# A change to a kernel

A Trainium2 kernel in raw Bass. Each change is traced through the code before it is run; then its result is given, and at the end why.

## The inputs

The reference program's inputs, by name, type and shape:

~~~text
x: float32 [6250, 256]
src: int32 [100000]
dst: int32 [100000]
edge_weight: float32 [100000]
L0_mix_W_qk: float32 [2, 256, 256]
L0_mix_b_qk: float32 [2, 256]
L0_mix_W_v: float32 [256, 256]
L0_mix_b_v: float32 [256]
L0_mix_gamma: float32 [256]
L0_mix_beta: float32 [256]
L0_ffn_gamma: float32 [256]
L0_ffn_beta: float32 [256]
L0_ffn_Wr: float32 [256, 8]
L0_ffn_br: float32 [8]
L0_ffn_W1: float32 [8, 256, 512]
L0_ffn_b1: float32 [8, 512]
L0_ffn_W2: float32 [8, 512, 256]
L0_ffn_b2: float32 [8, 256]
~~~

## The kernel

This version passes the check below. Parts that the changes do not touch are left out, as marked.

~~~python
from contextlib import ExitStack
import concourse.bass as bass
from concourse import mybir
F32 = mybir.dt.float32
BF16 = mybir.dt.bfloat16
I32 = mybir.dt.int32
U32 = mybir.dt.uint32
ALU = mybir.AluOpType
ACT = mybir.ActivationFunctionType
AX_X = mybir.AxisListType.X
P = 128
PI = 3.141592653589793
MAGIC = 12582912.0
TURN_HI = 6.28125
TURN_MID = 0.0019350051879882812
TURN_LO = 2.0 * PI - TURN_HI - TURN_MID
def gnn_layer(nc, x, src, dst, edge_weight, W_qk, b_qk, W_v, b_v, bn_gamma, bn_beta,
              gamma, beta, Wr, br, W1, b1, W2, b2, out):
    N, D = x.shape
    NE = src.shape[0]
    NX, _, H = W1.shape
    KB = D // P
    NT = (N + P - 1) // P
# ... lines 24 to 26 left out
    EP = 125
    EL = NE // EP
# ... lines 29 to 32 left out
    G = 4
# ... lines 34 to 37 left out
    GRP = 4 * P
# ... lines 39 to 45 left out
    DC = D + 2 * NX + 2
    AVG = D + 2 * NX
# ... lines 48 to 52 left out
    with ctx:
        def sb(name, shape, dt=F32):
            return ctx.enter_context(nc.sbuf_tensor(name, shape, dt))
# ... lines 56 to 90 left out
        prep = Carve(R3)
        i_f, j_f, g_i, g_j, cnt, incl, theta, turn = [prep(EL, parts=EP) for _ in range(8)]
        i_raw, j_raw = incl.bitcast(I32), cnt.bitcast(I32)
# ... lines 94 to 101 stand in the diff
        chunk = Carve(R1)
# ... lines 103 to 110 left out
        tb16 = chunk(G, dt=BF16)
# ... lines 112 to 132 left out
        wk, wv, Pacc, wq, wqT, bn = [soft(KB, D) for _ in range(6)]
        bvB = soft(D)
        addrow = Pacc.rearrange("p k d -> p (k d)")[:, 0:DC]
        addhi = Pacc.rearrange("p k d -> p (k d)")[:, DC:DC + DC // 2].bitcast(BF16)
        turned0 = soft(KB, D)
# ... lines 138 to 143 stand in the diff
        xm = [moe(DM) for _ in range(2)]
# ... lines 145 to 151 left out
        ident = sb("ident", [P, P])
        identb = sb("identb", [P, P], BF16)
        tri = sb("tri", [P, P])
        trib = sb("trib", [P, P], BF16)
        ones = sb("ones", [P, P])
# ... lines 157 to 166 left out
        seen = sb("seen", [P, 2, G])
        found = sb("found", [P, 3, G])
        Mrot = sb("Mrot", [P, KB, D])
        comb = sb("comb", [P, KB, DC])
        small = sb("small", [P, 16])
        bq_c = sb("bq_c", [P, KB])
        bk_c = sb("bk_c", [P, KB])
        bng_c = sb("bng_c", [P, KB])
        bnb_c = sb("bnb_c", [P, KB])
        gam_c = sb("gam_c", [P, KB])
        bet_c = sb("bet_c", [P, KB])
        wr_s = sb("wr_s", [P, KB, NX])
        wrg = sb("wrg", [P, KB, NX])
        add_c = sb("add_c", [P, KB])
        stdv = sb("stdv", [P, NT])
        brB = sb("brB", [P, NX])
        b1c = sb("b1c", [P, NX, H // P])
        addparts = sb("addparts", [96, DC], BF16)
# ... lines 185 to 195 left out
        ssum = sb("ssum", [P, KB])
        rsum = sb("rsum", [P, KB])
        n_groups_i = sb("n_groups_i", [1, 1], I32)
# ... lines 199 to 204 stand in the diff
        raw = sb("raw", [P, 2, 4, NX])
# ... lines 206 to 238 left out
        bank = [twin_banks[i // 2][:, 512 * (i % 2):512 * (i % 2) + 512] for i in range(8)]
# ... lines 240 to 243 left out
        TB, apV, misc = bank[4], bank[5], bank[7]
        apM = [bank[6][:, 0:D], bank[5][:, D:2 * D]]
        S = {}
        for n in ("const consts tables edges keys_loaded wload xld0a xld0b xld1 xld2 xld3 xld4 xld5 xld_tail sines cnt_ready poff_ready counts_own dve act pool pe recs_out ends_in "
                  "xn_ready xT_psum xT_done keys_psum ebias_ready exp_done exT_psum exT_done "
                  "mix_psum mix_acc LT_psum o1_psum W_done o2_psum Y_done Jt_own V_psum V_done M_psum M_done "
                  "blk_seen rows_in pos_seen recs_in sought_next found_own flds_own flds_ready TB_psum marks_ready Lready B_own B_ready GT_psum GT_done Rt_ready ST_ready Y_ready D_psum D_done "
                  "incl_out ends_out rec_out rstd_ready stats_own setup_dve ngroups combT_ok comb_pe comb_dve parts_own setup_own wrg_ok x2_psum x2_done "
                  "std_need squared std_done scl_ready z_ready msk_ready rank_psum slot_ready "
# ... lines 253 to 259 stand in the diff
            return nc.Fori(lo, hi, engines=bass.OrderedEngineSet([eng.engine]), head_slot={eng.engine: 0})
        def chain(eng, s):
            n = [0]
            def link(ins):
                n[0] += 1
                ins.then_inc(s, 1)
                eng.wait_ge(s, n[0])
            link.n = n
            return link
# ... lines 269 to 271 left out
        def settle(eng):
            eng.sem_inc(S["dve_settled"] if eng is nc.vector else S["pool_settled"], 1)
        def bcast_row(ap, n):
            return ap.rearrange("(a n) -> a n", a=1).broadcast_to([P, n])
        sub, v1, v2, v3, lim, isj, sg, twin, dj, tgt, oth, cs, co, csb, cob, single, lastw = [fld[:, i, :] for i in range(17)]
# ... lines 277 to 282 stand in the diff
            return v.rearrange("p (a d) -> p a d", a=1).broadcast_to([v.shape[0], nt, v.shape[1]])
        def half_of(q, h):
            return 2 * q - 1 + h if q else 0
        def group(q):
# ... lines 287 to 293 stand in the diff
        def _(sp):
# ... lines 295 to 297 left out
            for half, part in enumerate("ab"):
                sp.dma_start(x_all[:, 4 * half:4 * half + 4, :], xg_src[:, 4 * half:4 * half + 4, :]).then_inc(S["xld0" + part], 16)
# ... lines 300 to 308 left out
            for dstt, s in ((bq_c, b_qk[0]), (bng_c, bn_gamma), (bnb_c, bn_beta), (gam_c, gamma), (bet_c, beta)):
                with nc.allow_non_contiguous_dma(reason="one column of a small vector"):
                    sp.dma_start(dstt[:, :], s.rearrange("(k p) -> p k", p=P)).then_inc(S["wload"], 16)
            for dstt, s, n in ((bvB, b_v, D), (brB, br, NX)):
                sp.dma_start(dstt[:, :], bcast_row(s, n)).then_inc(S["wload"], 16)
            with nc.allow_non_contiguous_dma(reason="one column of a small vector"):
                sp.dma_start(b1c[:, :, :].rearrange("p e c -> p (e c)"), b1.rearrange("e (c p) -> p (e c)", p=P)).then_inc(S["b1_loaded"], 16)
            sp.wait_ge(S["recs_out"], 1)
            with nc.allow_non_contiguous_dma(reason="four words per partition"):
                sp.dma_start(ends_d, incl.rearrange("p (c l) -> p c l", l=BL)[:, :, BL - 1]).then_inc(S["ends_out"], 16)
            sp.dma_start(incl_out, incl[:, :]).then_inc(S["incl_out"], 16)
            sp.wait_ge(S["ends_out"], 16)
            sp.wait_ge(S["xn_ready"], 3)
            sp.dma_start(ends, ends_d.rearrange("a b -> (a b)").rearrange("(o n) -> o n", o=1).broadcast_to([P, NB])).then_inc(S["ends_in"], 16)
            sp.wait_ge(S["sines"], 2)
# ... lines 324 to 330 stand in the diff
                if e:
# ... lines 332 to 378 left out
        def _(pool):
# ... lines 380 to 407 left out
            link(nc.gpsimd.affine_select(out=tri[:, :], in_=tri[:, :], compare_op=ALU.is_ge, fill=1.0,
                                         base=0, pattern=[[-1, P]], channel_multiplier=1))
# ... lines 410 to 430 left out
            TSp(cnt, incl, -1.0, 2.0, ALU.mult, ALU.add).then_inc(S["cnt_ready"], 1)
# ... lines 432 to 435 left out
            link(TTp(g_j, i_f, j_f, ALU.subtract))
            link(TSp(rec[:, :, 7], g_j, 0.0, None, ALU.is_equal))
            part_turn = i_f
# ... lines 439 to 444 stand in the diff
            link(TSp(turn, theta, 0.0, None, ALU.max))
            link(TSp(part_turn, theta, 0.0, None, ALU.min))
# ... lines 447 to 456 stand in the diff
                settle(pool)
            def gather_blocks(k):
# ... lines 459 to 463 left out
                nc.gpsimd.tensor_copy(idx[:, 0, :], found[:, 1, :]).then_inc(S["idx_set"], 1)
                pool.wait_ge(S["idx_set"], k * 2 + 1)
                settle(pool)
                TSp(sought[:, :], sought[:, :], float(CAP * G), None, ALU.add).then_inc(S["sought_next"], 1)
# ... lines 468 to 485 left out
            def fields(k):
# ... lines 487 to 516 left out
                nc.gpsimd.tensor_copy(tb16, tgt).then_inc(S["flds_ready"], 1)
# ... lines 518 to 525 left out
            pool.wait_ge(S["xn_ready"], NG12 + 1)
            nc.gpsimd.memset(Bmat[:, :, :], 0.0)
            nc.gpsimd.memset(Jt[:, :, :], 0.0)
            nc.gpsimd.memset(keep[:, :, :], 1.0)
# ... lines 530 to 542 stand in the diff
                    out=send_d, out_offset=bass.IndirectOffsetOnAxis(ap=slot_all[0:r, t, c:c + 1], axis=0),
                    in_=row_all[0:r, t, :], in_offset=None).then_inc(S["next_sent" if c else "top_sent"], 16)
            for q in range(NG12 + 1):
# ... lines 546 to 596 left out
        def _(act):
# ... lines 598 to 602 left out
            def deviations(i):
                act.wait_ge(S["xstats_ok"], i + 1)
                t0, t1 = BATCH[i]
                nc.scalar.activation(stdv[:, t0:t1], mv[:, t0:t1, 1], ACT.Sqrt, bias=eps).then_inc(S["act"], 1)
            def norm_rows(q, b, W=GRP):
                nt, r = (W + P - 1) // P, W % P or P
                at_least(act, S["mix_psum"], q - 2)
                for t in range(nt):
                    tt = q * 4 + t
                    last = nc.scalar.activation(xng[b][0:r, t, :], x_all[0:r, bass.ds(tt, 1), :].rearrange("p a d -> p (a d)"), ACT.Identity,
                                                bias=nmr[0:r, bass.ds(tt, 1)], scale=rstd[0:r, bass.ds(tt, 1)])
                last.then_inc(S["xn_ready"], 1)
            def search(k, gs):
                at_least(act, S["sought_next"], k)
                for g in gs:
                    last = nc.scalar.activation(junk[:, g, :], ends, ACT.Sign, bias=sought[:, g:g + 1], scale=-1.0,
                                                accum_out=seen[:, 0, g:g + 1])
                if gs[-1] == G - 1:
                    last.then_inc(S["blk_seen"], 1)
            def search_in(k, gs):
                act.wait_ge(S["rows_in"], k * (16 * G) + 16 * G)
                for g in gs:
                    last = nc.scalar.activation(rows[:, g, :], rows[:, g, :], ACT.Sign, bias=sought_in[:, g:g + 1], scale=-1.0,
                                                accum_out=seen[:, 1, g:g + 1])
                if gs[-1] == G - 1:
                    last.then_inc(S["pos_seen"], 1)
            def turned_in(q, W=GRP):
                act.wait_ge(S["xT_psum"], q + 1)
                for kb in range(KB):
                    last = nc.scalar.activation(xnT[:, kb, bass.ds(q * GRP, W)], bank[kb][:, 0:W], ACT.Copy)
                last.then_inc(S["xT_done"], 1)
            def exps(q, W=GRP):
# ... lines 635 to 637 left out
                for kb in range(KB):
                    last = nc.scalar.activation(ex[:, kb, 0:W], bank[2 + kb][:, 0:W], ACT.Exp,
                                                bias=ebias[:, kb:kb + 1], accum_out=gsum[:, kb:kb + 1])
                last.then_inc(S["exp_done"], 1)
            def mix_step(q, b):
                norm_rows(q + 2, (b + 2) % 3, TAIL if isinstance(q, int) and q + 2 == NG12 else GRP)
                turned_in(q + 2, TAIL if isinstance(q, int) and q + 2 == NG12 else GRP)
# ... lines 645 to 669 stand in the diff
                if q == 4:
                    act.wait_ge(S["angles_ok"], 1)
# ... lines 672 to 686 stand in the diff
                act.wait_ge(S["V_psum"], k * G + (g + 1))
                nc.scalar.activation(Vs[:, :], apV[:, 0:D], ACT.Copy).then_inc(S["V_done"], 1)
            def moved_GT(k):
                for h in range(2):
                    act.wait_ge(S["GT_psum"], k * 2 + (h + 1))
                    nc.scalar.activation(GT[:, 2 * h:2 * h + 2, :], gb[h], ACT.Copy).then_inc(S["GT_done"], 1)
            def better(k, lv):
# ... lines 694 to 697 left out
                for hf in range(2):
                    act.wait_ge(S["o2_psum"], k * NEWT + (2 * lv + hf + 1))
                    nc.scalar.activation(into[0:P - d, 2 * hf:2 * hf + 2, d:P], o2[hf][0:P - d, :, d:P], ACT.Copy).then_inc(S["Y_done"], 1)
            def inverse_so_far(k):
                act.wait_ge(S["Y_done"], k * NEWT + (2 * LEVELS))
                nc.scalar.activation(Jt[:, :, :], Yt[:, :, :], ACT.Copy).then_inc(S["Jt_own"], 1)
            def last_writes(k):
                act.wait_ge(S["Rt_ready"], k + 1)
                act.wait_ge(S["M_psum"], k * (2 * G) + 2 * G)
# ... lines 707 to 714 stand in the diff
            with loop(act, 0, n) as k:
                moved_GT(k)
                search_in(k + 2, (0, 1))
# ... lines 718 to 727 left out
                apply_v(k, 3)
                better(k, 4)
                inverse_so_far(k)
# ... lines 731 to 738 stand in the diff
                dev = row_all[0:r, at:at + nt, DEV]
                for t in range(at, at + nt):
                    last = nc.scalar.activation(squares[0:r, t - at, :], row_all[0:r, t, 0:D], ACT.Square, bias=row_all[0:r, t, MEAN:MEAN + 1], scale=-1.0,
# ... lines 742 to 744 left out
                nc.scalar.activation(dev, dev, ACT.Sqrt, bias=eps_sq[0:r, :], scale=(1.0 + EPS) / D).then_inc(S["std_done"], 1)
# ... lines 746 to 762 left out
            def moe_in(i, b):
                act.wait_ge(S["xmT_psum"], i + 1)
                for kb in range(KB):
                    last = nc.scalar.activation(xmT[b][:, kb * P:(kb + 1) * P], bank[b][:, kb * P:(kb + 1) * P], ACT.Identity,
                                                bias=bet_c[:, kb:kb + 1], scale=gam_c[:, kb:kb + 1])
# ... lines 768 to 794 left out
        def _(dve):
            link = chain(dve, S["dve"])
            TT, TS, STT = nc.vector.tensor_tensor, nc.vector.tensor_scalar, nc.vector.scalar_tensor_tensor
# ... lines 798 to 800 left out
            def row_stats(loaded, lo, hi):
                dve.wait_ge(S[loaded], 16)
                for t in range(lo, hi):
                    last = nc.vector.bn_stats(stats[:, t, :], x_all[:, t, :])
                own(last)
                for t in range(lo, hi):
                    last = nc.vector.bn_aggr(mv[:, t, :], stats[:, t, :])
                return last
# ... lines 809 to 812 left out
            def scales(i):
                dve.wait_ge(S["act"], i + 1)
                t0, t1 = BATCH[i]
                own(nc.vector.reciprocal(rstd[:, t0:t1], stdv[:, t0:t1]))
# ... lines 817 to 826 stand in the diff
            base = link.n[0]
            PERM = 5
            def maxima(q, W=GRP):
# ... lines 830 to 836 left out
                TT(new_m[:, :], run_m[:, :], grp_m[:, :], ALU.max).then_inc(S["dve"], 1)
# ... lines 838 to 855 left out
            def weighted_sum(q):
                dve.wait_ge(S["mix_psum"], q + 1)
                for kb in range(KB):
                    last = STT(Pacc[:, kb, :], Pacc[:, kb, :], alpha2[:, kb:kb + 1], bank[6][:, kb * D:(kb + 1) * D],
                               ALU.mult, ALU.add)
                last.then_inc(S["mix_acc"], 1)
            def mix_step(q, b):
                const = isinstance(q, int)
                if not const or q > 0:
                    weighted_sum(q - 1)
                turned_exps(q, TAIL if const and q == NG12 else GRP)
                if not const or q + 1 <= NG12:
# ... lines 868 to 890 stand in the diff
                        mix_step(k * 3 + (b + 1), (b + 1) % 3)
            dve.wait_ge(S["counts_own"], 1)
            TS(small[0:1, 1:2], total[0:1, :], CAP * G / 2 - 0.5, 1.0 / (CAP * G), ALU.add, ALU.mult).then_inc(S["counts_own"], 1)
            dve.wait_ge(S["counts_own"], 2)
            TS(small[0:1, 1:2], small[0:1, 1:2], MAGIC, None, ALU.add).then_inc(S["counts_own"], 1)
            dve.wait_ge(S["counts_own"], 3)
            TS(small[0:1, 1:2], small[0:1, 1:2], -MAGIC, 1.0, ALU.add, ALU.max).then_inc(S["counts_own"], 1)
# ... lines 898 to 911 stand in the diff
                    last = STT(slotmask[:, g, :], col0[:, 0:P], lim[:, g:g + 1], col1[:, :], ALU.is_lt, ALU.mult)
                done(k, 1, last)
# ... lines 914 to 920 stand in the diff
# ... lines 921 to 938 left out
            def find_last(k):
                dve.wait_ge(S["D_psum"], k + 1)
                STT(lastw, misc[:, G * KB:G * KB + G], 0.0, single, ALU.is_equal, ALU.mult).then_inc(S["swap_ready"], 1)
# ... lines 942 to 951 left out
                nc.vector.tensor_copy(last16, lastw).then_inc(S["swapped"], 1)
# ... lines 953 to 967 left out
            def rows_read(k):
# ... lines 969 to 973 left out
                last.then_inc(S["B_ready"], 1)
            def apply_m(k, g):
                for kb in range(KB):
                    dve.wait_ge(S["M_psum"], k * (2 * G) + (2 * g + kb + 1))
                    last = STT(Mrot[:, kb, :], Mrot[:, kb, :], keep[:, g, kb:kb + 1], apM[kb], ALU.mult, ALU.add)
                last.then_inc(S["M_done"], 1)
            def kept(k):
                dve.wait_ge(S["M_done"], k * G + (G + 1))
# ... lines 982 to 1062 stand in the diff
                swap(k)
# ... lines 1064 to 1082 left out
                build_L(k1)
# ... lines 1084 to 1104 stand in the diff
            xl(nc.vector.memset(row_all[:, :, D:DM], 0.0))
# ... lines 1106 to 1275 left out
        def _(pe):
# ... lines 1277 to 1310 left out
            def mix_step(q, b):
                const = isinstance(q, int)
                turn_exps(q, TAIL if const and q == NG12 else GRP)
                if not const or q + 1 <= NG12:
                    keys(q + 1, TAIL if const and q + 1 == NG12 else GRP)
                if not const or q + 2 <= NG12:
                    turn_in(q + 2, (b + 2) % 3, TAIL if const and q + 2 == NG12 else GRP)
                weigh(q, b, TAIL if const and q == NG12 else GRP)
            turn_in(0, 0)
            pe.wait_ge(S["keys_loaded"], 32)
            keys(0)
# ... lines 1322 to 1343 stand in the diff
                pe.wait_ge(S["M_done"], k * G + (g + 1))
                pe.wait_ge(S["GT_done"], k * 2 + (g // 2 + 1))
                for kb in range(KB):
                    last = mm(apV[:, 0:D], GT[:, g, kb * P:(kb + 1) * P], Mrot[:, kb, :], start=(kb == 0), stop=(kb == KB - 1))
                last.then_inc(S["V_psum"], 1)
            def apply_m(k, g):
                pe.wait_ge(S["V_done"], k * G + (g + 1))
                if g == 0:
                    pe.wait_ge(S["GT_done"], k * 2 + 2)
                    pe.wait_ge(S["ST_ready"], k + 1)
                for rb in range(KB):
                    mm(apM[rb], STm[:, g, rb * P:(rb + 1) * P], Vs[:, :], start=True, stop=True).then_inc(S["M_psum"], 1)
            def turn_L(k):
                pe.wait_ge(S["Lready"], k + 1)
                for g in range(G):
                    last = tr(TB[:, g * P:(g + 1) * P], LmI[:, g, :], ident[:, :])
                last.then_inc(S["LT_psum"], 1)
# ... lines 1361 to 1392 left out
            def better(k, lv):
                for hf in range(2):
# ... lines 1395 to 1397 left out
                    d = reach(lv)
# ... lines 1399 to 1447 stand in the diff
                residual(k, 0)
# ... lines 1449 to 1468 left out
                count_later(k + 1)
# ... lines 1470 to 1489 stand in the diff
                j = half_of(q, h)
# ... lines 1491 to 1583 left out
~~~

## The check

Each version is built for the chip and then run in the instruction-level simulator with its race detector on. The run must end, and the outputs must be finite and agree with the reference within bounds. A version can fail by a data race, a semaphore race, a deadlock, NaN or inf, wrong values, a read of memory that it has not written, or a refusal by the build. The simulator fills memory that was never written with NaN and refuses most reads of bytes that still belong to an earlier tile.

## Change 1, to the kernel above

~~~diff
--- before.py
+++ after.py
@@ -94,8 +94,6 @@
         rec = prep(EL, REC, parts=EP)
         ex = prep(KB, GRP)
         exT = prep(4, D)
-        PT = prep(KB, D)
-        lam = prep(KB, D)
         stats = prep(NT, 6)
         w1s = R3[:, 0:NX * KB * H].rearrange("p (e k h) -> p e k h", e=NX, k=KB)
         w2s = R3[:, NX * KB * H:].rearrange("p (e k d) -> p e k d", e=NX, k=H // P)
@@ -138,6 +136,7 @@
         late = Carve(R4)
         xt = [late(4, D) for _ in range(2)]
         squares = late(4, D)
+        PT, lam = [squares[:, 2 * i:2 * i + 2, :] for i in range(2)]
         moe = Carve(R2)
         b2B = moe(NX, D)
         w1c = [moe(KB, H) for _ in range(2)]
@@ -199,6 +198,7 @@
         total = sb("total", [P, 1])
         poff = sb("poff", [P, 1])
         mvl = sb("mvl", [P, KB, 2])
+        lamstats = sb("lamstats", [P, KB, 6])
         csum = sb("csum", [P, KB])
         scl = sb("scl", [P, 2, 4])
         shift = sb("shift", [P, 2, 4])
@@ -253,7 +253,7 @@
                   "w_loaded bias_loaded ends_ready pads0 pads1 zeros_out entry_ready entry_psum tiles_ready top_sent next_sent gates_ok xt0 xt1 xm0 xm1 dest_ready back_own "
                   "xmT_psum xmT_done w1_own b1_loaded h_psum hT_done y_psum y_done ysc0 ysc1 "
                   "first0 first1 mixed u_done v_own t_done wexp_need wexp_done x_own r_own t_own "
-                  "scan_ok angles_ok xstats_ok pn_ok pT_ok lamstats_ok bn_ok dve_settled pool_settled idx_set empty_group swap_ready swapped").split():
+                  "scan_ok angles_ok xstats_ok pn_ok pT_ok lamstats_ok bn_ok hits_own M_ready comb_moved addrow_ok addparts_ok parts_made dve_settled pool_settled idx_set empty_group swap_ready swapped").split():
             S[n] = sem("s_" + n)
         block = ctx.enter_context(nc.Block())
         def loop(eng, lo, hi):
@@ -277,6 +277,8 @@
         posA, posB = pos[:, 0, :], pos[:, 1, :]
         c_t, c_o, c_cs, c_co, c_last = [cur[:, i, :] for i in range(5)]
         PERF = 7
+        def spread_into(k):
+            return misc if isinstance(k, int) else TB
         def reach(lv):
             return 2 << lv
         def over_tiles(v, nt):
@@ -287,7 +289,7 @@
             return (4, P) if q else (1, TAIL)
         def first_tile(q):
             return 4 * (q - 1) if q else FULL
-        BATCH = ((0, 4), (4, 8), (8, 24), (24, 40), (40, NT))
+        BATCH = ((0, 4), (4, 16), (16, 32), (32, NT))
         NG12 = FULL // 4
         xg_src = x[0:FULL * P, :].rearrange("(t p) d -> p t d", p=P)
         @block.sync
@@ -324,7 +326,7 @@
             sp.dma_start(rec_d.rearrange("(p l) r -> p (l r)", p=EP), rec.rearrange("p l r -> p (l r)")).then_inc(S["rec_out"], 16)
             sp.wait_ge(S["rec_out"], 16)
             sp.wait_ge(S["incl_out"], 16)
-            sp.wait_ge(S["bn_ok"], 1)
+            sp.wait_ge(S["mix_acc"], NG12 + 1)
             sp.wait_ge(S["recs_in"], 2 * 16 * G)
             sp.wait_ge(S["rows_in"], 3 * 16 * G)
             for e in range(NX):
@@ -439,6 +441,11 @@
             link(TSp(turn, theta, 1.0 / (2 * PI), MAGIC, ALU.mult, ALU.add))
             link(TSp(turn, turn, -MAGIC, None, ALU.add))
             for part in (TURN_HI, TURN_MID, TURN_LO):
+                if part == TURN_MID:
+                    pool.wait_ge(S["scan_ok"], 1)
+                    pool.wait_ge(S["poff_ready"], 1)
+                    link(TSp(incl, incl, poff[0:EP, :], None, ALU.add))
+                    TTp(rec[:, :, 5], incl, cnt, ALU.subtract).then_inc(S["recs_out"], 1)
                 link(TSp(part_turn, turn, -part, None, ALU.mult))
                 link(TTp(theta, theta, part_turn, ALU.add))
             link(TSp(theta, theta, 3.1415925, -3.1415925, ALU.min, ALU.max))
@@ -447,10 +454,6 @@
             link(TTp(turn, turn, part_turn, ALU.subtract))
             link(TSp(turn, turn, -1.0, PI / 2, ALU.mult, ALU.add))
             pool.sem_inc(S["angles_ok"], 1)
-            pool.wait_ge(S["scan_ok"], 1)
-            pool.wait_ge(S["poff_ready"], 1)
-            link(TSp(incl, incl, poff[0:EP, :], None, ALU.add))
-            TTp(rec[:, :, 5], incl, cnt, ALU.subtract).then_inc(S["recs_out"], 1)
             def found_by(k, i, last):
                 last.then_inc(S["found_own"], 1)
                 pool.wait_ge(S["found_own"], k * 4 + i)
@@ -530,13 +533,27 @@
             nc.gpsimd.tensor_copy(col0b, col0[:, :])
             nc.gpsimd.tensor_scalar(ident2, ident[:, :], 2.0, None, ALU.mult)
             nc.gpsimd.memset(STm[:, :, :], 0.0).then_inc(S["empty_group"], 1)
+            pool.wait_ge(S["empty_group"], 1)
+            pool.sem_inc(S["B_ready"], 1)
             gather_steps(1)
             gather_blocks(2)
-            pool.sem_inc(S["B_ready"], 1)
             with loop(pool, 0, n) as k:
                 fields(k + 1)
                 gather_steps(k + 2)
                 gather_blocks(k + 3)
+            pool.wait_ge(S["recs_in"], n * (16 * G) + 2 * 16 * G)
+            settle(pool)
+            pool.wait_ge(S["rows_in"], n * (16 * G) + 3 * 16 * G)
+            settle(pool)
+            pool.wait_ge(S["addrow_ok"], 1)
+            pl = chain(pool, S["addparts_ok"])
+            for i in range(3):
+                part = addparts[32 * i:32 * i + 1, :]
+                pl(nc.gpsimd.tensor_copy(addhi, addrow))
+                pl(nc.gpsimd.tensor_copy(part, addhi[32 * i:32 * i + 1, :]))
+                if i < 2:
+                    pl(TTp(addrow, addrow, addhi, ALU.subtract))
+            pool.sem_inc(S["parts_made"], 1)
             def send_row(t, c):
                 r = P if t < FULL else TAIL
                 nc.gpsimd.indirect_dma_start(
@@ -645,25 +662,26 @@
             deviations(0)
             act.wait_ge(S["rstd_ready"], 1)
             norm_rows(0, 0)
+            turned_in(0)
             deviations(1)
-            turned_in(0)
             act.wait_ge(S["rstd_ready"], 2)
             norm_rows(1, 1)
             turned_in(1)
-            deviations(2)
             exps(0)
-            act.wait_ge(S["rstd_ready"], 3)
             mix_step(0, 0)
             exps(1)
             mix_step(1, 1)
+            deviations(2)
             exps(2)
+            act.wait_ge(S["rstd_ready"], 3)
             mix_step(2, 2)
-            deviations(3)
             exps(3)
             mix_step(3, 0)
-            deviations(4)
+            deviations(3)
             exps(4)
-            act.wait_ge(S["rstd_ready"], 5)
+            act.wait_ge(S["ends_in"], 16)
+            search(0, range(G))
+            act.wait_ge(S["rstd_ready"], 4)
             for q in range(4, NG12 - 1):
                 mix_step(q, q % 3)
                 exps(q + 1)
@@ -672,15 +690,14 @@
                     nc.scalar.activation(rec[:, :, 4], theta[:, :], ACT.Sin).then_inc(S["sines"], 1)
                     nc.scalar.activation(rec[:, :, 3], turn[:, :], ACT.Sin).then_inc(S["sines"], 1)
                 if q == 5:
-                    act.wait_ge(S["ends_in"], 16)
-                    search(0, range(G))
+                    search(1, range(G))
                 if q == 6:
-                    search(1, range(G))
-                if q == 7:
                     search_in(0, range(G))
+                if q == 8:
+                    search(2, range(G))
+                if q == 9:
+                    search_in(1, range(G))
             exps(NG12, TAIL)
-            act.wait_ge(S["lamstats_ok"], 1)
-            nc.scalar.activation(small[:, 4:6], small[:, 6:8], ACT.Sqrt, bias=eps).then_inc(S["act"], 1)
             act.wait_ge(S["ngroups"], 1)
             n = act.value_load(n_groups_i[0:1, 0:1], min_val=1, max_val=4 * NE)
             def apply_v(k, g):
@@ -707,8 +724,6 @@
                 for g in range(G):
                     last = nc.scalar.activation(STm[:, g, :], Rt[:, g, :], ACT.Copy, scale=c_last[:, g:g + 1])
                 last.then_inc(S["ST_ready"], 1)
-            search_in(1, range(G))
-            search(2, range(G))
             act.sem_inc(S["Y_done"], 2)
             act.wait_ge(S["empty_group"], 1)
             act.sem_inc(S["ST_ready"], 1)
@@ -731,8 +746,14 @@
                 last_writes(k)
                 better(k, 5)
             moved_GT(n)
-            for g in range(G):
-                apply_v(n, g)
+            apply_v(n, 0)
+            apply_v(n, 1)
+            act.wait_ge(S["lamstats_ok"], 1)
+            nc.scalar.activation(small[:, 4:6], small[:, 6:8], ACT.Sqrt, bias=eps).then_inc(S["act"], 1)
+            apply_v(n, 2)
+            apply_v(n, 3)
+            act.wait_ge(S["pe"], 5)
+            nc.scalar.activation(comb[:, :, 0:D], bank[0].rearrange("p (a b) -> p a b", a=KB), ACT.Copy).then_inc(S["comb_moved"], 1)
             def norms(q, nt=4, r=P):
                 act.wait_ge(S["std_need"], q + 1)
                 at = first_tile(q)
@@ -817,10 +838,9 @@
                 STT(nmr[:, t0:t1], mv[:, t0:t1, 0], -1.0, rstd[:, t0:t1], ALU.mult, ALU.mult).then_inc(S["rstd_ready"], 1)
             row_stats("xld0a", 0, 4).then_inc(S["xstats_ok"], 1)
             scales(0)
-            row_stats("xld0b", 4, 8).then_inc(S["xstats_ok"], 1)
-            row_stats("xld1", 8, 16)
+            row_stats("xld0b", 4, 8)
+            row_stats("xld1", 8, 16).then_inc(S["xstats_ok"], 1)
             scales(1)
-            row_stats("xld2", 16, 24).then_inc(S["xstats_ok"], 1)
             nc.vector.memset(run_m[:, :], -1e30)
             nc.vector.memset(ssum[:, :], 0.0)
             link(nc.vector.memset(Pacc, 0.0))
@@ -868,23 +888,23 @@
                     maxima(q + 1, TAIL if const and q + 1 == NG12 else GRP)
             dve.wait_ge(S["keys_loaded"], 32)
             maxima(0)
+            row_stats("xld2", 16, 24)
+            mix_step(0, 0)
+            row_stats("xld3", 24, 32).then_inc(S["xstats_ok"], 1)
+            mix_step(1, 1)
             scales(2)
-            mix_step(0, 0)
             dve.wait_ge(S["cnt_ready"], 1)
             nc.vector.tensor_tensor_scan(incl, ones[0:EP, 0:1].broadcast_to([EP, EL]), cnt, 0.0, ALU.mult, ALU.add)\
                 .then_inc(S["scan_ok"], 1)
-            row_stats("xld3", 24, 32)
-            mix_step(1, 1)
-            row_stats("xld4", 32, 40).then_inc(S["xstats_ok"], 1)
+            row_stats("xld4", 32, 40)
+            mix_step(2, 2)
             dve.wait_ge(S["pe"], 1)
             nc.vector.tensor_copy(poff[:, :], misc[:, 0:1]).then_inc(S["poff_ready"], 1)
             nc.vector.tensor_copy(total[:, :], misc[:, 1:2]).then_inc(S["counts_own"], 1)
-            mix_step(2, 2)
-            scales(3)
             row_stats("xld5", 40, 48)
             tail_stats().then_inc(S["xstats_ok"], 1)
             mix_step(3, 0)
-            scales(4)
+            scales(3)
             def mix_steps(lo, hi):
                 with loop(dve, lo, hi) as k:
                     for b in range(3):
@@ -898,14 +918,10 @@
             dve.wait_ge(S["counts_own"], 4)
             nc.vector.tensor_copy(n_groups_i[:, :], small[0:1, 1:2]).then_inc(S["ngroups"], 1)
             mix_steps(1, (NG12 - 3) // 3)
-            for q in range(NG12 - 2, NG12 + 1):
-                mix_step(q, q % 3)
-            weighted_sum(NG12)
-            base2 = base + PERM * (NG12 + 1)
             MASKS, HITS, LATEST, MARKS, PARTS, PER = 0, 1, 2, 3, 4, 4
             def done(k, i, ins):
-                ins.then_inc(S["dve"], 1)
-                dve.wait_ge(S["dve"], k * PER + (base2 + i))
+                ins.then_inc(S["hits_own"], 1)
+                dve.wait_ge(S["hits_own"], k * PER + i)
             def slot_masks(k):
                 dve.wait_ge(S["flds_ready"], k + 1)
                 for g in range(G):
@@ -914,7 +930,7 @@
             def find_hits(k, gs):
                 dve.wait_ge(S["TB_psum"], k + 1)
                 for g in gs:
-                    tb = TB[:, g * P:(g + 1) * P]
+                    tb = spread_into(k)[:, g * P:(g + 1) * P]
                     STT(hits[:, g, :], tb, tgt[:, g:g + 1], slotmask[:, g, :], ALU.is_equal, ALU.mult)
                     last = STT(hits[:, G + g, :], tb, oth[:, g:g + 1], slotmask[:, g, :], ALU.is_equal, ALU.mult)
                 if gs[-1] == G - 1:
@@ -982,81 +998,26 @@
                 TS(keep[:, :, :], misc[:, 0:G * KB].rearrange("p (g k) -> p g k", g=G), -1.0, 1.0, ALU.mult,
                    ALU.add).then_inc(S["D_done"], 1)
                 dve.wait_ge(S["D_done"], k + 1)
-            link = chain(dve, S["setup_dve"])
-            dve.wait_ge(S["wload"], 16 * 10)
+            mix_step(NG12 - 2, (NG12 - 2) % 3)
             for kb in range(KB):
-                last = TS(wrg[:, kb, :], wr_s[:, kb, :], gam_c[:, kb:kb + 1], None, ALU.mult)
-            last.then_inc(S["wrg_ok"], 1)
-            link(nc.vector.reciprocal(rsum[:, :], ssum[:, :]))
-            dve.wait_ge(S["mix_acc"], NG12 + 1)
-            for kb in range(KB):
-                last = TS(Pacc[:, kb, :], Pacc[:, kb, :], rsum[:, kb:kb + 1], None, ALU.mult)
-            link(last)
-            dve.sem_inc(S["pn_ok"], 1)
+                last = nc.vector.tensor_copy(Mrot[:, kb, kb * P:(kb + 1) * P], ident[:, :])
+            last.then_inc(S["M_ready"], 1)
             dve.wait_ge(S["xn_ready"], NG12 + 1)
             slot_masks(0)
-            dve.wait_ge(S["pe"], 2)
-            link(nc.vector.tensor_copy(PT, bank[0].rearrange("p (a b) -> p a b", a=KB)))
-            dve.sem_inc(S["pT_ok"], 1)
-            link(nc.vector.tensor_copy(wqT, bank[1].rearrange("p (a b) -> p a b", a=KB)))
             find_hits(0, range(G))
-            dve.wait_ge(S["pe"], 3)
-            for kb in range(KB):
-                last = TT(lam[:, kb, :], bank[2][:, kb * D:(kb + 1) * D], bvB[:, :], ALU.add)
-            link(last)
-            for kb in range(KB):
-                last = nc.vector.bn_stats(stats[:, kb, :], lam[:, kb, :])
-            link(last)
-            for kb in range(KB):
-                last = nc.vector.bn_aggr(mvl[:, kb, :], stats[:, kb, :])
-            link(last)
-            link(nc.vector.tensor_copy(small[:, 6:8], mvl[:, :, 1]))
-            dve.sem_inc(S["lamstats_ok"], 1)
+            mix_step(NG12 - 1, (NG12 - 1) % 3)
             find_latest(0)
-            dve.wait_ge(S["act"], 6)
-            link(nc.vector.reciprocal(small[:, 8:10], small[:, 4:6]))
-            link(TT(small[:, 8:10], small[:, 8:10], bng_c[:, :], ALU.mult))
-            for kb in range(KB):
-                last = TS(lam[:, kb, :], lam[:, kb, :], mvl[:, kb, 0:1], small[:, 8 + kb:9 + kb], ALU.subtract, ALU.mult)
-            link(last)
-            for kb in range(KB):
-                last = TS(bn[:, kb, :], lam[:, kb, :], bnb_c[:, kb:kb + 1], None, ALU.add)
-            link(last)
-            dve.sem_inc(S["bn_ok"], 1)
             mark_latest(0)
+            mix_step(NG12, NG12 % 3)
             other_part(0)
             build_L(0)
-            for kb in range(KB):
-                last = nc.vector.tensor_copy(Mrot[:, kb, kb * P:(kb + 1) * P], ident[:, :])
-            link(last)
+            weighted_sum(NG12)
+            dve.wait_ge(S["M_ready"], 1)
+            dve.wait_ge(S["mix_acc"], NG12 + 1)
             dve.sem_inc(S["M_done"], 1)
-            find_last(0)
-            pl = chain(dve, S["parts_own"])
-            pl(nc.vector.memset(addrow[:, D + NX:DC], 0.0))
-            pl(nc.vector.memset(comb[:, :, AVG:DC], 0.0))
-            pl(nc.vector.memset(addparts[:, :], 0.0))
-            dve.wait_ge(S["pe"], 4)
-            pl(nc.vector.tensor_copy(add_c[:, :], bank[3][:, 2 * NX:2 * NX + KB]))
-            for kb in range(KB):
-                last = STT(comb[:, kb, D + NX:AVG], bank[3][:, 0:NX], -1.0 / D, wrg[:, kb, :], ALU.mult, ALU.add)
-            pl(last)
-            dve.sem_inc(S["setup_own"], 1)
-            pl(TT(brB[:, :], bank[3][:, NX:2 * NX], brB[:, :], ALU.add))
-            nc.vector.tensor_copy(comb[:, :, 0:D], bank[0].rearrange("p (a b) -> p a b", a=KB))
-            pl(nc.vector.tensor_copy(turned0, bank[1].rearrange("p (a b) -> p a b", a=KB)))
-            pl(nc.vector.tensor_copy(addrow[:, 0:D], bank[2][:, 0:D]))
-            dve.wait_ge(S["pe"], 5)
-            pl(nc.vector.tensor_copy(addrow[:, D:D + NX], bank[7][:, 0:NX]))
             dve.wait_ge(S["empty_group"], 1)
             first_guess(0)
-            pl(nc.vector.tensor_reduce(addrow[:, AVG:AVG + 1], addrow[:, 0:D], AX_X, ALU.add))
-            pl(TS(addrow[:, AVG:AVG + 1], addrow[:, AVG:AVG + 1], 1.0 / D, None, ALU.mult))
-            for i in range(3):
-                part = addparts[32 * i:32 * i + 1, :]
-                pl(nc.vector.tensor_copy(addhi, addrow))
-                pl(nc.vector.tensor_copy(part, addhi[32 * i:32 * i + 1, :]))
-                if i < 2:
-                    pl(TT(addrow, addrow, addhi, ALU.subtract))
+            find_last(0)
             n = dve.value_load(n_groups_i[0:1, 0:1], min_val=1, max_val=4 * NE)
             with loop(dve, 0, n) as k:
                 k1 = k + 1
@@ -1084,21 +1045,78 @@
                 find_last(k1)
                 kept(k)
                 first_guess(k1)
-            for g in range(G):
-                apply_m(n, g)
+            link = chain(dve, S["setup_dve"])
+            dve.wait_ge(S["wload"], 16 * 10)
+            for kb in range(KB):
+                last = TS(wrg[:, kb, :], wr_s[:, kb, :], gam_c[:, kb:kb + 1], None, ALU.mult)
+            last.then_inc(S["wrg_ok"], 1)
+            link(nc.vector.reciprocal(rsum[:, :], ssum[:, :]))
+            dve.wait_ge(S["mix_acc"], NG12 + 1)
+            for kb in range(KB):
+                last = TS(Pacc[:, kb, :], Pacc[:, kb, :], rsum[:, kb:kb + 1], None, ALU.mult)
+            link(last)
+            dve.sem_inc(S["pn_ok"], 1)
+            pl = chain(dve, S["parts_own"])
+            pl(nc.vector.memset(comb[:, :, AVG:DC], 0.0))
+            pl(nc.vector.memset(addparts[:, :], 0.0))
+            dve.wait_ge(S["pe"], 2)
+            link(nc.vector.tensor_copy(PT, bank[0].rearrange("p (a b) -> p a b", a=KB)))
+            dve.sem_inc(S["pT_ok"], 1)
+            apply_m(n, 0)
+            link(nc.vector.tensor_copy(wqT, bank[1].rearrange("p (a b) -> p a b", a=KB)))
+            pl(nc.vector.memset(addrow[:, D + NX:DC], 0.0))
+            dve.wait_ge(S["pe"], 3)
+            for kb in range(KB):
+                last = TT(lam[:, kb, :], bank[2][:, kb * D:(kb + 1) * D], bvB[:, :], ALU.add)
+            link(last)
+            for kb in range(KB):
+                last = nc.vector.bn_stats(lamstats[:, kb, :], lam[:, kb, :])
+            link(last)
+            for kb in range(KB):
+                last = nc.vector.bn_aggr(mvl[:, kb, :], lamstats[:, kb, :])
+            link(last)
+            link(nc.vector.tensor_copy(small[:, 6:8], mvl[:, :, 1]))
+            dve.sem_inc(S["lamstats_ok"], 1)
+            apply_m(n, 1)
+            dve.wait_ge(S["act"], 5)
+            link(nc.vector.reciprocal(small[:, 8:10], small[:, 4:6]))
+            link(TT(small[:, 8:10], small[:, 8:10], bng_c[:, :], ALU.mult))
+            for kb in range(KB):
+                last = TS(lam[:, kb, :], lam[:, kb, :], mvl[:, kb, 0:1], small[:, 8 + kb:9 + kb], ALU.subtract, ALU.mult)
+            link(last)
+            for kb in range(KB):
+                last = TS(bn[:, kb, :], lam[:, kb, :], bnb_c[:, kb:kb + 1], None, ALU.add)
+            link(last)
+            dve.sem_inc(S["bn_ok"], 1)
+            apply_m(n, 2)
+            dve.wait_ge(S["pe"], 4)
+            pl(nc.vector.tensor_copy(add_c[:, :], bank[3][:, 2 * NX:2 * NX + KB]))
+            for kb in range(KB):
+                last = STT(comb[:, kb, D + NX:AVG], bank[3][:, 0:NX], -1.0 / D, wrg[:, kb, :], ALU.mult, ALU.add)
+            pl(last)
+            dve.sem_inc(S["setup_own"], 1)
+            pl(TT(brB[:, :], bank[3][:, NX:2 * NX], brB[:, :], ALU.add))
+            pl(nc.vector.tensor_copy(addrow[:, 0:D], bank[2][:, 0:D]))
+            pl(nc.vector.tensor_reduce(addrow[:, AVG:AVG + 1], addrow[:, 0:D], AX_X, ALU.add))
+            pl(TS(addrow[:, AVG:AVG + 1], addrow[:, AVG:AVG + 1], 1.0 / D, None, ALU.mult))
+            dve.wait_ge(S["pe"], 6)
+            nc.vector.tensor_copy(addrow[:, D:D + NX], bank[7][:, 0:NX]).then_inc(S["addrow_ok"], 1)
+            apply_m(n, 3)
             dve.wait_ge(S["recs_in"], n * (16 * G) + 2 * 16 * G)
             dve.wait_ge(S["rows_in"], n * (16 * G) + 3 * 16 * G)
             dve.wait_ge(S["Y_ready"], n + 1)
             dve.wait_ge(S["M_done"], n * G + (G + 1))
-            TT(turned0, turned0, Mrot[:, :, :], ALU.add).then_inc(S["combT_ok"], 1)
+            dve.wait_ge(S["pe"], 7)
+            TT(turned0, bank[1].rearrange("p (a b) -> p a b", a=KB), Mrot[:, :, :], ALU.add).then_inc(S["combT_ok"], 1)
             dve.wait_ge(S["comb_pe"], 1)
-            TT(comb[:, :, 0:D], comb[:, :, 0:D], bank[0].rearrange("p (a b) -> p a b", a=KB), ALU.add).then_inc(S["comb_dve"], 1)
+            dve.wait_ge(S["comb_moved"], 1)
+            TT(comb[:, :, 0:D], comb[:, :, 0:D], TB.rearrange("p (a b) -> p a b", a=KB), ALU.add).then_inc(S["comb_dve"], 1)
             dve.wait_ge(S["comb_dve"], 1)
             nc.vector.tensor_reduce(csum[:, :], comb[:, :, 0:D], AX_X, ALU.add).then_inc(S["comb_dve"], 1)
             dve.wait_ge(S["comb_dve"], 2)
             TS(comb[:, :, AVG], csum[:, :], 1.0 / D, None, ALU.mult)
             dve.wait_ge(S["comb_pe"], 2)
-            nc.vector.tensor_copy(comb[:, :, D:D + NX], bank[3][:, 0:KB * NX].rearrange("p (a e) -> p a e", a=KB)).then_inc(S["comb_dve"], 1)
+            nc.vector.tensor_copy(comb[:, :, D:D + NX], bank[6][:, 0:KB * NX].rearrange("p (a e) -> p a e", a=KB)).then_inc(S["comb_dve"], 1)
             nc.vector.memset(ohb[:, :, :], 0.0)
             nc.vector.memset(topd[:, :], 0.0)
             xl = chain(dve, S["x_own"])
@@ -1322,22 +1340,20 @@
             turn_in(1, 1)
             mix_step(0, 0)
             mix_step(1, 1)
+            mix_step(2, 2)
             pe.wait_ge(S["scan_ok"], 1)
             mm(misc[:, 0:1], tri[0:EP, :], incl[:, EL - 1:EL], start=True, stop=True)
             mm(misc[:, 1:2], ones[0:EP, :], incl[:, EL - 1:EL], start=True, stop=True).then_inc(S["pe"], 1)
-            mix_step(2, 2)
             mix_step(3, 0)
             def mix_steps(lo, hi):
                 with loop(pe, lo, hi) as k:
                     for b in range(3):
                         mix_step(k * 3 + (b + 1), (b + 1) % 3)
             mix_steps(1, (NG12 - 3) // 3)
-            for q in range(NG12 - 2, NG12 + 1):
-                mix_step(q, q % 3)
             def spread_targets(k):
                 pe.wait_ge(S["flds_ready"], k + 1)
                 for g in range(G):
-                    last = mm(TB[:, g * P:(g + 1) * P], tb16[:, g:g + 1].broadcast_to([P, P]), identb[:, :],
+                    last = mm(spread_into(k)[:, g * P:(g + 1) * P], tb16[:, g:g + 1].broadcast_to([P, P]), identb[:, :],
                               start=True, stop=True)
                 last.then_inc(S["TB_psum"], 1)
             def apply_v(k, g):
@@ -1399,49 +1415,12 @@
                     for g in (2 * hf, 2 * hf + 1):
                         last = mm(o2[hf][0:P - d, g % 2, d:P], Wc[:, g, 0:P - d], Yt[:, g, d:P], start=True, stop=True)
                     last.then_inc(S["o2_psum"], 1)
+            mix_step(NG12 - 2, (NG12 - 2) % 3)
             spread_targets(0)
-            pe.wait_ge(S["wload"], 16 * 10)
-            pe.wait_ge(S["pn_ok"], 1)
-            for src_, bk in ((Pacc, 0), (wq, 1)):
-                for a in range(KB):
-                    for b in range(KB):
-                        last = tr(bank[bk][:, b * D + a * P:b * D + (a + 1) * P], src_[:, a, b * P:(b + 1) * P], ident[:, :])
-            last.then_inc(S["pe"], 1)
-            pe.wait_ge(S["pT_ok"], 1)
-            for db in range(KB):
-                for kb in range(KB):
-                    last = mm(bank[2][:, db * D:(db + 1) * D], PT[:, kb, db * P:(db + 1) * P], wv[:, kb, :],
-                              start=(kb == 0), stop=(kb == KB - 1))
-            last.then_inc(S["pe"], 1)
-            pe.wait_ge(S["bn_ok"], 1)
-            pe.wait_ge(S["wrg_ok"], 1)
-            for kb in range(KB):
-                mm(bank[3][:, 0:NX], ones[:, :], wrg[:, kb, :], start=(kb == 0), stop=(kb == KB - 1))
-            for kb in range(KB):
-                mm(bank[3][:, NX:2 * NX], bet_c[:, kb:kb + 1].broadcast_to([P, P]), wr_s[:, kb, :], start=(kb == 0), stop=(kb == KB - 1))
-            for rb in range(KB):
-                for kb in range(KB):
-                    mm(bank[3][:, 2 * NX + rb:2 * NX + rb + 1], bn[:, kb, rb * P:(rb + 1) * P], bq_c[:, kb:kb + 1],
-                       start=(kb == 0), stop=(kb == KB - 1))
+            mix_step(NG12 - 1, (NG12 - 1) % 3)
+            mix_step(NG12, NG12 % 3)
+            turn_L(0)
             count_later(0)
-            turn_L(0)
-            for ib in range(KB):
-                for kb in range(KB):
-                    mm(bank[0][:, ib * D:(ib + 1) * D], wqT[:, kb, ib * P:(ib + 1) * P], bn[:, kb, :],
-                       start=(kb == 0), stop=(kb == KB - 1))
-            for rb in range(KB):
-                for kb in range(KB):
-                    mm(bank[1][:, rb * D:(rb + 1) * D], bn[:, kb, rb * P:(rb + 1) * P], wqT[:, kb, :],
-                       start=(kb == 0), stop=(kb == KB - 1))
-            for kb in range(KB):
-                last = mm(bank[2][:, 0:D], bq_c[:, kb:kb + 1].broadcast_to([P, P]), bn[:, kb, :],
-                          start=(kb == 0), stop=(kb == KB - 1))
-            last.then_inc(S["pe"], 1)
-            pe.wait_ge(S["setup_own"], 1)
-            for a in range(KB):
-                last = mm(bank[7][:, 0:NX], add_c[:, a:a + 1].broadcast_to([P, P]), comb[:, a, D + NX:AVG],
-                          start=(a == 0), stop=(a == KB - 1))
-            last.then_inc(S["pe"], 1)
             n = pe.value_load(n_groups_i[0:1, 0:1], min_val=1, max_val=4 * NE)
             with loop(pe, 0, n) as k:
                 transform(k)
@@ -1470,20 +1449,70 @@
                 better(k, 5)
                 turn_L(k + 1)
             transform(n)
-            for g in range(G):
-                apply_v(n, g)
-                apply_m(n, g)
+            pe.wait_ge(S["wload"], 16 * 10)
+            pe.wait_ge(S["pn_ok"], 1)
+            for src_, bk in ((Pacc, 0), (wq, 1)):
+                for a in range(KB):
+                    for b in range(KB):
+                        last = tr(bank[bk][:, b * D + a * P:b * D + (a + 1) * P], src_[:, a, b * P:(b + 1) * P], ident[:, :])
+            last.then_inc(S["pe"], 1)
+            apply_v(n, 0)
+            def values(db):
+                for kb in range(KB):
+                    last = mm(bank[2][:, db * D:(db + 1) * D], PT[:, kb, db * P:(db + 1) * P], wv[:, kb, :],
+                              start=(kb == 0), stop=(kb == KB - 1))
+                return last
+            pe.wait_ge(S["pT_ok"], 1)
+            values(0)
+            apply_m(n, 0)
+            values(1).then_inc(S["pe"], 1)
+            apply_v(n, 1)
+            pe.wait_ge(S["wrg_ok"], 1)
+            for kb in range(KB):
+                mm(bank[3][:, 0:NX], ones[:, :], wrg[:, kb, :], start=(kb == 0), stop=(kb == KB - 1))
+            for kb in range(KB):
+                mm(bank[3][:, NX:2 * NX], bet_c[:, kb:kb + 1].broadcast_to([P, P]), wr_s[:, kb, :], start=(kb == 0), stop=(kb == KB - 1))
+            apply_m(n, 1)
+            apply_v(n, 2)
+            apply_m(n, 2)
+            pe.wait_ge(S["bn_ok"], 1)
+            for rb in range(KB):
+                for kb in range(KB):
+                    mm(bank[3][:, 2 * NX + rb:2 * NX + rb + 1], bn[:, kb, rb * P:(rb + 1) * P], bq_c[:, kb:kb + 1],
+                       start=(kb == 0), stop=(kb == KB - 1))
+            for kb in range(KB):
+                last = mm(bank[2][:, 0:D], bq_c[:, kb:kb + 1].broadcast_to([P, P]), bn[:, kb, :],
+                          start=(kb == 0), stop=(kb == KB - 1))
+            last.then_inc(S["pe"], 1)
+            apply_v(n, 3)
+            for ib in range(KB):
+                for kb in range(KB):
+                    last = mm(bank[0][:, ib * D:(ib + 1) * D], wqT[:, kb, ib * P:(ib + 1) * P], bn[:, kb, :],
+                              start=(kb == 0), stop=(kb == KB - 1))
+            last.then_inc(S["pe"], 1)
+            pe.wait_ge(S["setup_own"], 1)
+            for a in range(KB):
+                last = mm(bank[7][:, 0:NX], add_c[:, a:a + 1].broadcast_to([P, P]), comb[:, a, D + NX:AVG],
+                          start=(a == 0), stop=(a == KB - 1))
+            last.then_inc(S["pe"], 1)
+            apply_m(n, 3)
+            for rb in range(KB):
+                for kb in range(KB):
+                    last = mm(bank[1][:, rb * D:(rb + 1) * D], bn[:, kb, rb * P:(rb + 1) * P], wqT[:, kb, :],
+                              start=(kb == 0), stop=(kb == KB - 1))
+            last.then_inc(S["pe"], 1)
             pe.wait_ge(S["M_done"], n * G + (G + 1))
             for a in range(KB):
                 for b in range(KB):
-                    last = tr(bank[0][:, b * D + a * P:b * D + (a + 1) * P], Mrot[:, a, b * P:(b + 1) * P], ident[:, :])
+                    last = tr(TB[:, b * D + a * P:b * D + (a + 1) * P], Mrot[:, a, b * P:(b + 1) * P], ident[:, :])
             last.then_inc(S["comb_pe"], 1)
             pe.wait_ge(S["combT_ok"], 1)
             for ib in range(KB):
                 for a in range(KB):
-                    last = mm(bank[3][:, ib * NX:(ib + 1) * NX], turned0[:, a, ib * P:(ib + 1) * P], comb[:, a, D + NX:AVG],
+                    last = mm(bank[6][:, ib * NX:(ib + 1) * NX], turned0[:, a, ib * P:(ib + 1) * P], comb[:, a, D + NX:AVG],
                               start=(a == 0), stop=(a == KB - 1))
             last.then_inc(S["comb_pe"], 1)
+            pe.wait_ge(S["parts_made"], 1)
             pe.wait_ge(S["comb_dve"], 3)
             def sum_pe(q, h):
                 nt, r = group(q)
~~~

### Trace

1. The diff, hunk by hunk.
- PT and lam leave R3 (`prep`) and become halves of `squares` in R4. `stats` moves down in R3. New `lamstats` is 2*6 floats.
- New semaphores: hits_own, M_ready, comb_moved, addrow_ok, addparts_ok, parts_made.
- `spread_into`: misc (bank 7) for an int k, else TB (bank 4).
- BATCH goes from five ranges to four.
- SP: the `bn_ok` wait before the expert weights becomes `mix_acc`.
- Pool: the incl/rec[5] block moves inside the angle loop. B_ready is raised earlier. The addparts split moves here, after the loop.
- ACT: deviations, search and search_in are re-placed. The variance Sqrt and a new comb copy come after the loop.
- DVE: stats and scales are re-placed. Group 0 preparation is threaded between the last mix steps. The setup goes behind the loop and between apply_m calls.
- PE: the same reordering. Results now use TB, bank 1 and bank 6, and `pe` runs to 7.

2. Batches. `xstats_ok` is raised after tiles 0-3, 8-15, 24-31 and the tail, so 4 times for 4 `deviations`. ACT raises `act` to 4, and the later Sqrt makes 5. DVE waits `S["act"], 5`, which agrees. norm_rows(2) and (3) read tiles 8-15, covered by rstd_ready 2. norm_rows(4) in mix_step(2) follows the wait for 3. norm_rows(8) (tiles 32-35) in mix_step(6) follows the wait for 4. DVE scales(2) waits act 3, from deviations(2) after ACT mix_step(1). That needs only PE and DVE work up to mix_step(1). No cycle.

3. Scan and offsets. DVE raises `scan_ok` before mix_step(2). PE does mix_step(2), then the two count matmuls, giving pe = 1. DVE copies poff after mix_step(2). Pool waits at TURN_MID for `poff_ready`, so its write to incl follows both matmul reads. Pool then raises recs_out, SP fetches ends, and ACT waits ends_in after exps(4). exps(4) needs maxima(4) in DVE mix_step(3), after the poff copy. Pool does not wait on ACT there. `angles_ok` is awaited only at q == 4. This closes.

4. Does an earlier search starve? The last tile counts (48 full) give NG12 = 12, so the ACT loop runs q = 4..10. search(1) at q = 5 needs sought_next 1, from gather_blocks(0). search_in(0) at 6 needs rows_in 64. search(2) at 8 needs sought_next 2, and search_in(1) at 9 needs rows_in 128, both from gather_blocks(1). The visible Pool wait `xn_ready, NG12 + 1` stands after the left-out lines that hold that call, while gather_blocks(2) follows it. ACT reaches norm_rows(12) at q = 10 without it. Whether `ends`, `rows` or `junk` share bytes with x tiles still to be normalised rests on carve lines left out: search(0) now runs with tiles 0-23 done, where it had 0-31. That stays open as a risk.

5. Group 0 masks early. DVE waits `xn_ready` 13 before slot_masks(0). ACT has then read every x tile, and the DVE statistics are long past. PE's spread_targets(0) writes misc after mix_step(10); the only older reads of misc, poff and total, are ordered by later DVE-to-PE handshakes. DVE find_hits(0) reads misc. Could count_later(0) overwrite misc during that read? PE now runs `turn_L(0)` first, which waits `Lready` 1, raised by build_L(0), behind find_hits(0). Closed.

6. `done`: hits_own starts at 0, and slot_masks waits 0*4+1. Four increments per k match PER = 4. The mix steps keep `dve` to themselves, with base taken before them. M_ready rises with the Mrot diagonal, is awaited, and then M_done is raised after mix_acc 13. So PE writes to bank 6 follow weighted_sum(12).

7. SP overwrites R3 at mix_acc 13. Readers of ex and exT are ordered by mix_psum, rec by rec_out, and theta/turn by sines. stats is finished on DVE, and the later variance uses lamstats outside R3. Good.

8. After the loop, PE. Transposes into banks 0 and 1 need pn_ok, and pe = 2. apply_v(n,0) waits GT_done 2n+1 before values(0) writes bank 2, and apply_m(n,0) waits 2n+2 before bank 3 is touched. The gb line, which gives GT's banks, is left out. The o2 reads at the last level may be covered by a wait in `transform`, also left out; the initial two Y_done increments are consistent with one.

9. Counts: pe 3 is values(1), 4 the bias row, 5 bank 0, 6 bank 7, 7 bank 1. DVE reads bank 2 at 3; PE rewrites it after bn_ok, which follows that read. Bank 0 is rewritten after pT_ok. wqT is copied before lamstats, so bank 1 is free by bn_ok. Bank 7 is rewritten after setup_own, behind find_last(n) and kept. DVE reads it at 6. ACT reads bank 0 at 5 and PE leaves bank 0 alone after that until it has waited `comb_dve` 3, which DVE raises behind `comb_moved`. The accumulation pairs finish before another starting matmul hits their bank.

10. Deadlock there? DVE apply_m(n,0) needs PE values(0), which needs pT_ok, raised before. lamstats_ok precedes DVE apply_m(n,1). ACT takes it after apply_v(n,1), then V_done for g = 2. PE apply_v(n,2) needs M_done 4n+3, raised by DVE apply_m(n,1) before its waits on later work. apply_v(n,3) follows apply_m(n,2). setup_own is raised before DVE waits for 6. Every wait finds its increment earlier in a free queue.

11. PT and lam: `squares` is the third (4, D) block of `late`. PE reads PT by pe 3, and lam is last read before bn_ok. ACT norms write squares only behind std_need. Which earlier buffer shares R4 is left out; three (4, D) blocks fit the three xng buffers, dead by then.

12. Pool parts. recs_in n*64+128 is groups 0..n+1, and rows_in n*64+192 is blocks 0..n+2, both exact. addrow_ok is attached to the last addrow write, and earlier writes are chained. The memset of addparts is chained on DVE before it. Each Pool step waits on its own semaphore, operands are SBUF only, and source and destination share a partition. PE waits parts_made. The Pacc memset follows pe 2, so Pacc has been transposed.

13. Final sums: `TT(turned0, bank[1]...)` has one PSUM input, and so has the TB sum. comb_moved orders ACT's copy before the DVE add. PE writes bank 6 after combT_ok, past all apM reads. PE's read of comb at D+NX:AVG is disjoint from ACT's 0:D.

14. Weighing: no printed line leads to a fault. The riskiest new access is find_hits(0) reading misc, closed by `turn_L(0)` ahead of `count_later(0)`. The remaining doubt is overlays in left-out carves. The forecast is a pass.

Verdict before the run: it passes the check (chance of passing: 69 in 100).

### Result

The version passed the check. It also gave the right result on a Trainium2 chip.

## Why change 1 passed

A near version failed with a data race:

~~~text
RaceCondition: Serialization hazard (Pool instruction with Q7 core 2 reading SBUF partitions 32-47 then Pool instruction with Q7 core 0 reading SBUF partitions 32-47): the earlier instruction completes at semaphore $147 >= 1152 and engine Pool has only waited for $147 >= 1088 when the current instruction issues; two Q7 cores both reading, or both writing, the same 16 SBUF partitions at the same time can corrupt data and hang the Pool engine (seen on trn2 hardware). Make the Pool engine wait for the earlier instruction's completion before it issues the current one.
Earlier instruction:
[cut]
~~~

From that version to this one:

~~~diff
--- before.py
+++ after.py
@@ -542,7 +542,10 @@
                 gather_steps(k + 2)
                 gather_blocks(k + 3)
+            pool.wait_ge(S["recs_in"], n * (16 * G) + 2 * 16 * G)
+            settle(pool)
+            pool.wait_ge(S["rows_in"], n * (16 * G) + 3 * 16 * G)
+            settle(pool)
             pool.wait_ge(S["addrow_ok"], 1)
             pl = chain(pool, S["addparts_ok"])
-            pl(nc.gpsimd.memset(addparts[:, :], 0.0))
             for i in range(3):
                 part = addparts[32 * i:32 * i + 1, :]
@@ -1056,4 +1059,5 @@
             pl = chain(dve, S["parts_own"])
             pl(nc.vector.memset(comb[:, :, AVG:DC], 0.0))
+            pl(nc.vector.memset(addparts[:, :], 0.0))
             dve.wait_ge(S["pe"], 2)
             link(nc.vector.tensor_copy(PT, bank[0].rearrange("p (a b) -> p a b", a=KB)))
~~~

The easiest place to break is Pool's new tail. The last gathers may still be reading when `part = addparts[32 * i:32 * i + 1, :]` is filled from `addhi[32 * i:32 * i + 1, :]`. At i = 1 that copy starts at partition 32, so Q7 core 0 serves partitions 32-47. In an operand starting at partition 0, core 2 serves them.

The passing version first waits `S["recs_in"], n * (16 * G) + 2 * 16 * G` and `S["rows_in"], n * (16 * G) + 3 * 16 * G`. These totals cover steps 0 to n+1 and blocks 0 to n+2, every gather Pool issued.

The near version lacks both waits. Its message has core 2 reading 32-47 in an instruction complete at 1152, with Pool having waited only for 1088. The gap is 64 = 16*G, one gather round. 1152 fits `recs_in` at n = 16 or `rows_in` at n = 15; the cut text leaves open which. The later instruction is likely the i = 1 copy.

`addrow_ok` comes from DVE, which raises it before its own waits for the last gathers, and the `pl` chain waits only for the tail's own instructions, so neither covers the last gathers. The Trainium skill's GPSIMD page supports the basis: consecutive Pool instructions are no barrier between cores.

The trace in hindsight. The forecast was right. Step 12 comes closest to the deciding place: it recounts both gather waits correctly, as groups 0 to n+1 and blocks 0 to n+2. It never says what they protect, and it does not set the start at partition 32 against cores still serving gathers. Step 14 names `find_hits(0)` reading misc as the riskiest access, so the real risk was closed without being recognised.

Steps 4, 8 and 11 rest on left-out carves, the gb line, `transform` and the R4 overlay. The pass settles these in the simulator for the input tested, and the chip run gave the right result.

To carry over. When Pool compute that reads operands starting at partition 32 or 64 is placed after Pool gathers, check that a wait or an explicit drain on Pool covers the full completion count of every gather issued, including those issued ahead for later rounds. A wait on another engine's semaphore does not cover them unless that engine had waited for those gathers, directly or through other engines' waits and increments, before its increment, and a chain among the new instructions does not cover them.
